# A change to a kernel

A Trainium2 kernel in raw Bass for eight cores. Each change is traced through the code before it is run; then its result is given, and at the end why.

## The kernel

This version passes the check below. Parts that the changes do not touch are left out, as marked.

~~~python
from contextlib import ExitStack
import concourse.bass as bass
import numpy as np
from concourse import mybir
F32 = mybir.dt.float32
F32R = mybir.dt.float32r
I32 = mybir.dt.int32
ALU = mybir.AluOpType
ACT = mybir.ActivationFunctionType
AX_X = mybir.AxisListType.X
CORES = 8
P = 128
C, L = 512, 1024
CH = C // P
HEADS = 8
HD = C // HEADS
PAIRS = HEADS // 2
HALF = 512
SC = L // P
UNITS = PAIRS * SC
# ... lines 21 to 24 left out
HI, LO = 0, 1
ALL_PASSES = (0, 1, 2)
SPLITS = ((HI, HI), (LO, HI), (HI, LO))
Q_SCALE = HD ** -0.5
NF4 = (-1.0, -0.6961928009986877, -0.5250730514526367, -0.39491748809814453, -0.28444138169288635,
       -0.18477343022823334, -0.09105003625154495, 0.0, 0.07958029955625534, 0.16093020141124725,
# ... lines 31 to 93 stand in the diff
            w_kv, w_q, w_out, w_ffn, qidx, scales, b_k1, b_v1, vectors1, consts, out):
    with ExitStack() as ctx:
        def sem(name):
            return ctx.enter_context(nc.semaphore(name))
# ... lines 98 to 100 left out
        def place(name, at, shape, dt=F32):
            size = int(np.prod(shape[1:])) * 4
            assert at * KB + size <= room, (name, at * KB + size, room)
            return nc.alloc_sbuf_tensor_at(name, shape, dt, offset=base + int(at * KB))
# ... lines 105 to 110 left out
        wkv_raw = place("wkv_raw", 32, [P, CH, 2 * C])
# ... lines 112 to 118 left out
        nf4_w = place("nf4_w", 72, [P, CH, C])
# ... lines 120 to 122 left out
        m1 = place("m1", 80, [P, 2, CH, C], F32R)
        scaled = place("scaled", 80, [P, 4, HALF])
# ... lines 125 to 135 stand in the diff
        raw_p = place("raw_p", 160, [P, CH, C])
        raw_qk = place("raw_qk", 176, [P, PAIRS, CH, 2 * P])
        a_sb = place("a_sb", 160, [P, 2, CH, L], F32R)
        a_whole = place("a_whole", 176, [P, CH, L])
# ... lines 140 to 146 stand in the diff
        bv1_rows = place("bv1_rows", 195, [P, C])
        ctx_sb = place("ctx_sb", 197, [P, PAIRS, P])
        k_max_run = place("k_max_run", 199, [P, C])
        bv0_rows = place("bv0_rows", 201, [P, C])
        total = place("total", 201, [P, HALF])
        w_total = [total, place("w_total1", 188, [P, HALF])]
# ... lines 153 to 156 left out
        MEAN_OF, ONES, IDENT = range(3)
        small_at = [205.0]
        def small(name, shape):
            at = small_at[0]
            small_at[0] += -(-int(np.prod(shape[1:])) * 4 // 32) * 32 / KB
            return place(name, at, shape)
        bias0 = small("bias0", [P, 5, CH])
        BQ, BK, BP, GW, GB = range(5)
        bias1 = small("bias1", [P, 2, CH])
        BQ1, BO1 = range(2)
        bq_scaled = small("bq_scaled", [P, CH])
# ... lines 168 to 174 stand in the diff
         k_inv, m_bias, ob) = (small(n, [P, CH]) for n in (
             "g_mean", "dev", "dev2", "spread", "g_var", "g_rstd", "g_scale", "g_tmp", "g_shift", "wl_sum", "wl_mean",
             "wq_sum", "wq_mean", "k_max", "k_inv", "m_bias", "ob"))
        var_eps = small("var_eps", [P, 4, 4])
        rstd = small("rstd", [P, 4, 4])
        vec_split = place("vec_split", small_at[0], [P, 2, 4], F32R)
        s_ps = [ctx.enter_context(nc.psum_tensor(f"scores{h}", [P, L], F32)) for h in range(2)]
        pv_ps = ctx.enter_context(nc.psum_tensor("pv_ps", [P, L], F32))
        fill_ps = [ctx.enter_context(nc.psum_tensor(f"fill{i}", [P, HALF], F32)) for i in range(2)]
        tile_ps = [fill_ps[0][:, :], fill_ps[1][:, :], pv_ps[:, 0:HALF], pv_ps[:, HALF:L]]
# ... lines 185 to 192 left out
        const_loaded, x_loaded, qk_loaded = sem("const_loaded"), [[sem(f"x_loaded{i}{h}") for h in range(2)] for i in range(CH)], [
            sem(f"qk_loaded{i}") for i in range(PAIRS)]
        wv_loaded, bv0_loaded, wp_loaded, const1_loaded = (sem(n) for n in (
            "wv_loaded", "bv0_loaded", "wp_loaded", "const1_loaded"))
        nf4_q_loaded, nf4_scale_loaded, wkv_loaded, rows1_loaded = (sem(n) for n in (
# ... lines 198 to 204 stand in the diff
        qk_hi, qk_split, wv_hi, wv_split, wp_hi, wp_split = (sem(n) for n in (
            "wqk_hi", "wqk_split", "wv_hi", "wv_split", "wp_hi", "wp_split"))
        ready = {k: sem(f"{k}_tile_ready") for k in ("QK", "V", "W")}
        evacuated = {k: sem(f"{k}_tile_evacuated") for k in ("QK", "V", "W")}
# ... lines 209 to 214 stand in the diff
        nf4_lined, nf4_folded, nf4_scaled, nf4_zero_set = (sem(n) for n in ("nf4_lined", "nf4_folded", "nf4_scaled", "nf4_zero_set"))
        w_summed, wkv_hi, wkv_split = (sem(n) for n in ("w_summed", "wkv_hi", "wkv_split"))
        made = {k: sem(f"l1_{k}_made") for k in ("H", "K", "V", "WF", "M", "A", "O", "Y")}
        left = {k: sem(f"l1_{k}_left_psum") for k in ("H", "K", "V", "WF", "M", "A", "O", "Y")}
        t_hi, t_lo, t2_ready, t2_hi, t2_lo = (sem(n) for n in ("t_hi", "t_lo", "t2_ready", "t2_hi", "t2_lo"))
# ... lines 220 to 234 left out
        mb_made, mb_left, ob_made, ob_ready, biased = (sem(n) for n in ("mb_made", "mb_left", "ob_made", "ob_ready", "biased"))
        scaled_ready, stored = sem("scaled_ready"), sem("stored")
        def cols(half):
            return slice(half * HALF, (half + 1) * HALF)
        def tile_count(t):
# ... lines 240 to 256 stand in the diff
            sp.dma_start(gmat[:, :], group_mean).then_inc(const_loaded, 16)
            sp.dma_start(bias0[:, :, :], vectors0).then_inc(const_loaded, 16)
            sp.dma_start(raw_qk[:, 0, :, :], w_qk[:, 0, :, :]).then_inc(qk_loaded[0], 16)
            sp.dma_start(raw_v[:, :, :], w_v).then_inc(wv_loaded, 16)
            sp.dma_start(bv0_rows[:, :], b_v0.partition_broadcast(P)).then_inc(bv0_loaded, 16)
            for pair in range(1, PAIRS):
                sp.dma_start(raw_qk[:, pair, :, :], w_qk[:, pair, :, :]).then_inc(qk_loaded[pair], 16)
            sp.dma_start(cst[:, :, :], consts).then_inc(const1_loaded, 16)
            sp.dma_start(bias1[:, :, :], vectors1).then_inc(const1_loaded, 16)
            sp.wait_ge(xn_hi, 8)
# ... lines 267 to 284 stand in the diff
            sp.wait_ge(nf4_folded, NF4_TOTAL)
            sp.dma_start(bk_rows[:, :], b_k1.partition_broadcast(P)).then_inc(rows1_loaded, 16)
            sp.dma_start(bv1_rows[:, :], b_v1.partition_broadcast(P)).then_inc(rows1_loaded, 16)
            sp.wait_ge(wkv_split, CH)
            sp.dma_start(wffn_raw[:, :, :], w_ffn).then_inc(wffn_loaded, 16)
# ... lines 290 to 300 left out
        def _(pe):
            def split_product(out_ps, stationary, moving, steps=None, before_chunk=None):
                all_steps = [(c, a, m) for c in range(CH) for a, m in SPLITS]
                chunk = None
                for k in steps or range(len(all_steps)):
# ... lines 306 to 309 left out
                    mm = pe.matmul(out_ps, stationary(a, c), moving(m, c), start=(k == 0), stop=(k == len(all_steps) - 1))
                return mm
# ... lines 312 to 320 stand in the diff
                        pe.wait_ge(xn_hi, CH * half + c + 1)
                        if 2 in passes:
                            pe.wait_ge(xn_lo[c % 2], 2 * half + c // 2 + 1)
                if t[0] in "QK":
                    kind, pair, half = t
                    pe.wait_ge(qk_split, 2 * pair + (1 if kind == "Q" else 2))
                    n = 0 if kind == "Q" else P
                    mm = split_product(bank, lambda a, c: wqk[pair][:, a, c, n:n + P],
                                       lambda m, c: xn[:, m, c, cols(half)], steps, lambda c: input_ready(c, half))
                elif t[0] == "V":
                    s = t[1]
                    pe.wait_ge(wv_split, CH)
                    mm = split_product(bank, lambda a, c: xn[:, a, c, s * P:(s + 1) * P], lambda m, c: wv[:, m, c, :], steps,
                                       lambda c: input_ready(c, s // 4))
                else:
                    pe.wait_ge(w_summed, 3 * (t[1] + 1))
                    pe.wait_ge(const1_loaded, 32)
# ... lines 338 to 367 stand in the diff
                if n >= 4:
                    kind, j = MAIN[n - 4]
                    pe.wait_ge(left[kind], j + 1)
                return main_ps[MAIN_BANK[t]]
            def projection(j, chunks):
# ... lines 373 to 382 stand in the diff
                                   lambda m, c: a_sb[:, m, c, cols(half)], [3 * c + n for c in chunks for n in range(3)],
                                   lambda c: pe.wait_ge(a_done, 2 * c + half + 1) if c < CH - 1 else pe.wait_ge(a_last, half + 1))
                if CH - 1 in chunks:
                    mm.then_inc(made["H"], 1)
# ... lines 387 to 391 left out
            for _ in range(WARM_UP):
                pe.matmul(pv_ps[:, HALF:HALF + P], gmat[:, :], gmat[:, :], start=True, stop=True)
            for c in range(CH):
                for passes in ((0, 1), (2,)):
                    for t in PROLOGUE[:2]:
# ... lines 397 to 418 stand in the diff
                    pe.wait_ge(centred, CH * job)
                pe.matmul(rows_ps, cst[:, MEAN_OF, :], totals[job % 2][:, :], start=True, stop=True).then_inc(mean_ready, 1)
            def variance(job):
                pe.wait_ge(sq_total_ready, job + 1)
                for n in range(4):
                    mm = pe.matmul(var_ps[:, job, n:n + 1], totals[job % 2][:, n * P:(n + 1) * P], cst[:, MEAN_OF, 0:1], start=True, stop=True)
# ... lines 425 to 492 left out
            def ffn_out(j, chunks):
# ... lines 494 to 497 left out
                if j < 7:
                    mm = split_product(bank, lambda a, c: wf[:, a, c, o * P:(o + 1) * P], lambda m, c: t2_split[:, m, c, cols(half)],
                                       steps_of(chunks), lambda c: pe.wait_ge(t2_lo, CH * half + c + 1))
                    if CH - 1 in chunks:
                        mm.then_inc(made["Y"], 1)
                else:
                    pe.wait_ge(centred, CH * 4)
                    for ps, part in zip(last_ps, LAST_PARTS):
# ... lines 506 to 515 stand in the diff
            for j in range(4, 8):
                projection(j, FIRST)
                if j == 5:
                    mean(0)
                projection(j, SECOND)
# ... lines 521 to 576 left out
        def _(act):
            def split_qk_weights(pair):
                act.wait_ge(qk_loaded[pair], 16)
                for n, scale in ((0, Q_SCALE), (P, 1.0)):
                    nc.scalar.activation(wqk[pair][:, HI, :, n:n + P], raw_qk[:, pair, :, n:n + P], ACT.Copy, scale=scale)\
                        .then_inc(qk_hi, 1)
            def qk_tile(t):
# ... lines 584 to 603 stand in the diff
                    act.wait_ge(wp_split, CH)
# ... lines 605 to 611 stand in the diff
            def attention_hi_of_raw(pair):
                for half in range(2):
                    act.wait_ge(a_raw, 2 * pair + half + 1)
                    nc.scalar.activation(a_sb[:, HI, pair, cols(half)], a_whole[:, pair, cols(half)], ACT.Copy).then_inc(a_hi, 1)
            split_qk_weights(0)
            act.wait_ge(gn_chain, 10)
            for n in range(8):
                half, c = n // CH, n % CH
                nc.scalar.activation(xn[:, HI, c, cols(half)], x_in[:, c, cols(half)], ACT.Identity, scale=g_scale[:, c:c + 1],
                                     bias=g_shift[:, c:c + 1]).then_inc(xn_hi, 1)
            act.wait_ge(wv_loaded, 16)
            for c in range(0, CH, 2):
                nc.scalar.activation(wv[:, HI, c:c + 2, :], raw_v[:, c:c + 2, :], ACT.Copy).then_inc(wv_hi, 2)
# ... lines 625 to 646 stand in the diff
                for c in W_HI.get(k, ()):
                    act.wait_ge(ready["QK"], 16)
                    act.wait_ge(evacuated["W"], CH + c + 1)
                    nc.scalar.activation(wkv[:, HI, c, :], wkv_raw[:, c, :], ACT.Copy).then_inc(wkv_hi, 1)
            attention_hi(PAIRS - 1)
# ... lines 652 to 715 left out
        def _(dve):
            def split_qk_weights(pair):
                for n in range(2):
                    dve.wait_ge(qk_hi, 2 * pair + n + 1)
                    at = slice(n * P, (n + 1) * P)
                    hi, lo, raw = wqk[pair][:, HI, :, at].bitcast(F32), wqk[pair][:, LO, :, at], raw_qk[:, pair, :, at]
                    nc.vector.scalar_tensor_tensor(out=lo, in0=raw, scalar=(Q_SCALE, 1.0)[n], in1=hi, op0=ALU.mult,
                                                   op1=ALU.subtract).then_inc(qk_split, 1)
# ... lines 724 to 747 stand in the diff
                    if t[0] == "V":
# ... lines 749 to 758 stand in the diff
                    dve.wait_ge(nf4_zero_set, 1)
                table = nf4_w[:, c, :]
                upper = nf4_line[:, NF4_SLOT[1], :]
                if j == PIECES - 1:
                    dve.wait_ge(nf4_folded, step)
                    nc.vector.scalar_tensor_tensor(out=table, in0=table, scalar=0.0, in1=upper, op0=ALU.min, op1=ALU.add)\
                        .then_inc(nf4_folded, 1)
                    return
                first, part = NF4_LINES[j + 1]
                line = nf4_line[:, NF4_SLOT[j + 1], :]
                dve.wait_ge(nf4_lined, PIECES * c + j + 2)
                if part == "B":
                    if j > 0:
                        dve.wait_ge(nf4_folded, step - 1)
                    before = nf4_zero[:, 0:1].to_broadcast([P, C]) if j == 0 else upper
                    ins = nc.vector.scalar_tensor_tensor(out=upper, in0=line, scalar=NF4[first], in1=before, op0=ALU.add, op1=ALU.max)
                else:
                    if j > 1:
# ... lines 777 to 797 stand in the diff
            for i in range(CH):
# ... lines 799 to 802 left out
                ins = nc.vector.bn_aggr(mv[:, i, :], st[:, i, :, :])
# ... lines 804 to 823 left out
            for half in range(2):
                for c in range(CH):
                    nc.vector.tensor_scalar(xn_scaled[:, c, cols(half)], x_in[:, c, cols(half)], g_scale[:, c:c + 1],
                                            g_shift[:, c:c + 1], ALU.mult, ALU.add).then_inc(x_scaled, 1)
                    if c % 2 == 1:
                        dve.wait_ge(x_scaled, CH * half + c)
                        dve.wait_ge(xn_hi, CH * half + c)
                        nc.vector.tensor_tensor(xn[:, LO, c - 1, cols(half)], xn_scaled[:, c - 1, cols(half)], xn[:, HI, c - 1, cols(half)].bitcast(F32), ALU.subtract)\
# ... lines 832 to 854 stand in the diff
                nc.vector.tensor_tensor(a_sb[:, LO, PAIRS - 1, cols(half)], pv_ps[:, cols(half)],
                                        a_sb[:, HI, PAIRS - 1, cols(half)].bitcast(F32), ALU.subtract).then_inc(a_last, 1)
# ... lines 857 to 899 left out
                nc.vector.scalar_tensor_tensor(out=ke[:, n, :], in0=main_ps[MAIN_BANK["K", n]], scalar=rstd[:, n // 4, n % 4:n % 4 + 1],
                                               in1=bk_rows[:, :], op0=ALU.mult, op1=ALU.add).then_inc(left["K"], 1)
# ... lines 902 to 1081 left out
        def _(pool):
# ... lines 1083 to 1097 left out
            def attention_lo(pair, half):
                pool.wait_ge(a_hi, 2 * pair + half + 1)
                nc.gpsimd.tensor_tensor(a_sb[:, LO, pair, cols(half)], a_whole[:, pair, cols(half)],
                                        a_sb[:, HI, pair, cols(half)].bitcast(F32), ALU.subtract).then_inc(a_done, 1)
            def nf4_line_of(step):
                c, j = step // PIECES, step % PIECES
                first, slope = NF4_LINES[j][0], NF4_SLOPE[j]
                if NF4_LINES[j] == (6, "A"):
                    first = 7
                if step == 0:
                    pool.wait_ge(nf4_q_loaded, 16)
                if j == 1 and c > 0:
                    pool.wait_ge(nf4_folded, PIECES * c)
                elif 2 <= j <= 4 and c > 0:
                    pool.wait_ge(nf4_folded, PIECES * (c - 1) + j + 3)
                elif j > 4:
                    pool.wait_ge(nf4_folded, PIECES * c + j - 3)
                dst = nf4_w[:, c, :] if NF4_SLOT[j] is None else nf4_line[:, NF4_SLOT[j], :]
                nc.gpsimd.tensor_scalar(dst, nf4_q[:, c, :], -float(first), slope, ALU.add, ALU.mult).then_inc(nf4_lined, 1)
            def w_lo(c):
# ... lines 1118 to 1142 stand in the diff
                half, buffer, before = job % 2, totals[job % 2], 4 * (job // 2) + (2 if squares else 0)
                if squares:
# ... lines 1145 to 1194 left out
def kernel(**inputs):
# ... lines 1196 to 1225 left out
        "vectors1": columns(b1[:C], a["L1_attn_b_out"]),
        "consts": np.stack([np.full((P, P), 1 / C, np.float32), np.ones((P, P), np.float32), np.eye(P, dtype=np.float32)], axis=1),
# ... lines 1228 to 1234 stand in the diff
    r = run_bass_kernel_spmd(nc, in_maps, core_ids=list(range(CORES)))
    y = np.stack([r.results[core]["out_0"] for core in range(CORES)])
    return np.ascontiguousarray(y.transpose(0, 2, 1, 3)).reshape(CORES, C, 32, 32)
~~~

## The check

Each version is built for the chip and then run in the instruction-level simulator with its race detector on. The run must end, and the outputs must be finite and agree with the reference within bounds. A version can fail by a data race, a semaphore race, a deadlock, NaN or inf, wrong values, a read of memory that it has not written, or a refusal by the build. The simulator fills memory that was never written with NaN and refuses most reads of bytes that still belong to an earlier tile.

## Change 1, to the kernel above

~~~diff
--- before.py
+++ after.py
@@ -31,63 +31,67 @@
        0.24611230194568634, 0.33791524171829224, 0.44070982933044434, 0.5626170039176941,
        0.7229568362236023, 1.0)
 QK_ORDER = [("K", 0, 0), ("Q", 0, 0), ("Q", 0, 1), ("K", 0, 1)]
-QK_ORDER += [(kind, pair, half) for pair in range(1, PAIRS) for half in range(2) for kind in ("Q", "K")]
+QK_ORDER += [(kind, pair, half) for pair in range(1, PAIRS) for kind in ("Q", "K") for half in range(2)]
 FIRST, SECOND, WHOLE = (0, 1), (2, 3), (0, 1, 2, 3)
+DUOS = UNITS // 2
 PROLOGUE = QK_ORDER[:4] + [("V", 0)]
 FILL = {
-    0: [(("V", 1), WHOLE), (("V", 2), WHOLE)],
-    1: [(("V", 3), WHOLE), (("V", 4), WHOLE)],
-    2: [(("V", 5), WHOLE), (("V", 6), WHOLE)],
-    3: [(("V", 7), WHOLE), (("Q", 1, 0), WHOLE)],
-    4: [(("K", 1, 0), WHOLE)],
-    5: [(("Q", 1, 1), FIRST)],
-    6: [(("Q", 1, 1), SECOND)],
-    7: [(("K", 1, 1), FIRST)],
-    8: [(("K", 1, 1), SECOND)],
+    0: ([("Q", 1, 0), ("V", 1)], [("V", 2)]),
+    1: ([("Q", 1, 1), ("V", 3)], [("V", 4)]),
+    2: ([("K", 1, 0), ("V", 5)], [("V", 6)]),
+    3: ([("V", 7)], []),
 }
-for _n, _tile in enumerate(QK_ORDER[8:]):
-    FILL[9 + 2 * _n] = [(_tile, FIRST)]
-    FILL[10 + 2 * _n] = [(_tile, SECOND)]
-W_MEAN_AT = (25, 26)
-for _half, _k in enumerate(W_MEAN_AT):
-    FILL[_k] = [(("W", _half), WHOLE)]
-FILL_USERS = [(t, n % 4) for n, t in enumerate(PROLOGUE)]
-_full = len(PROLOGUE)
-for _k in sorted(FILL):
-    for _t, _chunks in FILL[_k]:
-        if _t[0] == "W":
-            FILL_USERS.append((_t, 1 - FILL_USERS[-1][1]))
-        elif 0 in _chunks:
-            FILL_USERS.append((_t, _full % 2))
-            _full += 1
-FILL_BANK = dict(FILL_USERS)
-def fill_bank_user_before(tile):
-    n = [t for t, _ in FILL_USERS].index(tile)
-    earlier = [t for t, bank in FILL_USERS[:n] if bank == FILL_BANK[tile]]
+for _n, _tile in enumerate(QK_ORDER[7:]):
+    FILL[4 + _n] = ([_tile], [])
+FILL[13] = ([("W", 0), ("W", 1)], [])
+EARLY_H = {14: [(0, (0, 1))], 15: [(0, (2,)), (1, (0, 1))]}
+def pv_banks(pair):
+    return (0, 1) if pair % 2 == 0 else (2, 3)
+BANK_USERS = list(zip(PROLOGUE, (0, 1, 2, 3, 0)))
+_turn = 0
+for _duo in range(DUOS):
+    _first, _second = FILL.get(_duo, ([], []))
+    for _k in (2 * _duo - 1, 2 * _duo):
+        _pair = max(_k, 0) // SC
+        if _k == 2 * _duo - 1:
+            _free = pv_banks(1 - _pair % 2)
+            if _k % SC == SC - 1:
+                _turn = 1
+            for _tile in _first + _second:
+                BANK_USERS.append((_tile, _free[_turn]))
+                _turn = 1 - _turn
+        if _k >= 0 and _k % SC == 0:
+            for _half in range(2):
+                BANK_USERS.append((("PV", _pair, _half), pv_banks(_pair)[_half]))
+            _turn = 0
+BANK = dict(BANK_USERS)
+def bank_user_before(user):
+    n = [t for t, _ in BANK_USERS].index(user)
+    earlier = [t for t, bank in BANK_USERS[:n] if bank == BANK[user]]
     return earlier[-1] if earlier else None
-def finished(k, place):
-    return [t for t, chunks in FILL.get(k, [])[place:place + 1] if CH - 1 in chunks]
+def tiles_of(kind, duo, place):
+    return [t for t in FILL.get(duo, ([], []))[place] if (t[0] == "V") == (kind == "V") and t[0] != "W"]
 NF4_LINES = ((6, "A"), (8, "B"), (4, "A"), (10, "B"), (2, "A"), (12, "B"), (0, "A"), (14, "B"))
 NF4_SLOT = (None, 3, 0, 1, 2, 0, 1, 2)
 PIECES = len(NF4_LINES)
 NF4_SLOPE = tuple(float(np.float32(NF4[first + 1] - NF4[first])) for first, _ in NF4_LINES)
 NF4_TOTAL = PIECES * CH
-NF4_PER_UNIT, NF4_FIRST_UNIT = 2, 5
+NF4_PER_UNIT, NF4_FIRST_UNIT = 2, 10
 def nf4_steps(k):
     at = (k - NF4_FIRST_UNIT) * NF4_PER_UNIT
     return range(max(at, 0), max(0, min(at + NF4_PER_UNIT, NF4_TOTAL)))
 def nf4_folds(k):
     at = (k - NF4_FIRST_UNIT - 1) * NF4_PER_UNIT - 1
     return range(max(at, 0), max(0, min(at + NF4_PER_UNIT, NF4_TOTAL)))
-W_SUM = {11: [(0, 1)], 13: [(0, 2)], 15: [(0, 3)], 17: [(1, 1)], 19: [(1, 2)], 21: [(1, 3)]}
+W_SUM = {13 + 2 * n: (n // 3, n % 3 + 1) for n in range(6)}
 W_CENTRE = {26: [(0, 0), (0, 1)], 27: [(0, 2), (0, 3)], 28: [(1, 0), (1, 1)], 29: [(1, 2), (1, 3)]}
 W_HI = {29: (0,), 30: (1,), 31: (2, 3)}
-EARLY_H = {29: 0, 30: 1}
 WP_LO = {4 + c: c for c in range(CH)}
 MAIN = ([("H", j) for j in range(8)] + [("K", n) for n in range(SC)] + [("V", n) for n in range(SC)]
         + [("WF", 0), ("WF", 1)] + [("M", p) for p in range(PAIRS)] + [("WF", 2), ("WF", 3)]
         + [("A", c) for c in range(CH)] + [("O", j) for j in range(8)] + [("Y", j) for j in range(8)])
 MAIN_BANK = {t: n % 4 for n, t in enumerate(MAIN)}
+DEEP = 3
 LAST_PARTS = (slice(0, HALF // 2), slice(HALF // 2, HALF))
 WARM_UP = 5
 def program(nc, x, w_qk, w_v, w_proj, b_v0, vectors0, group_mean,
@@ -125,11 +129,12 @@
         diag = place("diag", 92, [P, 2, 4, P], F32R)
         kk = place("kk", 96, [P, 2, 2, L], F32R)
         qq = place("qq", 112, [P, 2, 2, L], F32R)
+        qk_side = {"K": kk, "Q": qq}
         t_split = place("t_split", 96, [P, 2, CH, L], F32R)
         v_sb = place("v_sb", 128, [P, SC, C])
         raw_v = place("raw_v", 128, [P, CH, C])
         tok = place("tok", 128, [P, CH, L])
-        probs = place("probs", 144, [P, 2, 2, L])
+        probs = [place(f"probs{n}", at, [P, 2, L]) for n, at in enumerate((144, 152, 208))]
         ke = place("ke", 144, [P, SC, C])
         a_mat = place("a_mat", 144, [P, 2, CH, C], F32R)
         x_in = place("x_in", 160, [P, CH, L])
@@ -140,7 +145,7 @@
         wffn = place("wffn", 160, [P, 2, CH, C], F32R)
         wlora = place("wlora", 176, [P, 2, CH, C], F32R)
         t2_split = place("t2_split", 160, [P, 2, CH, L], F32R)
-        vs = place("vs", 192, [P, 2, 2 * HD])
+        vs = place("vs", 216, [P, 2, 2, 2 * HD])
         ones = place("ones", 192, [P, P], F32R)
         nf4_line = place("nf4_line", 193, [P, 4, C])
         bk_rows = place("bk_rows", 193, [P, C])
@@ -168,7 +173,9 @@
         neg_half = small("neg_half", [P, CH])
         nf4_zero = small("nf4_zero", [P, 1])
         nf4_scale = small("nf4_scale", [P, CH, C // NF4_BLOCK])
-        neg_max, row_sum, inv_sum = (small(n, [P, 2, 2]) for n in ("neg_max", "row_sum", "inv_sum"))
+        neg_max, max_shift, half_weight, row_sum, weighed_sum, factor = (small(n, [P, DEEP, 2, 2]) for n in (
+            "neg_max", "max_shift", "half_weight", "row_sum", "weighed_sum", "factor"))
+        joint_max, sum_both, inv_sum = (small(n, [P, DEEP, 2]) for n in ("joint_max", "sum_both", "inv_sum"))
         st = small("st", [P, CH, 2, 6])
         mv = small("mv", [P, CH, 2])
         (g_mean, dev, dev2, spread, g_var, g_rstd, g_scale, g_tmp, g_shift, wl_sum, wl_mean, wq_sum, wq_mean, k_max,
@@ -198,7 +205,6 @@
             "nf4_q_loaded", "nf4_scale_loaded", "wkv_loaded", "rows1_loaded"))
         res_loaded = [sem(f"res_loaded{i}") for i in range(CH)]
         wq_loaded, wffn_loaded, wo_loaded = sem("wq_loaded"), sem("wffn_loaded"), sem("wo_loaded")
-        k_copied = [sem(f"k_copied{h}") for h in range(2)]
         const_made, stats_done, gn_chain, gn_tile = sem("const_made"), sem("stats_done"), sem("gn_chain"), sem("gn_tile")
         gn_power, x_scaled, xn_hi = sem("gn_power"), sem("x_scaled"), sem("xn_hi")
         xn_lo = [sem("xn_lo_dve"), sem("xn_lo_pool")]
@@ -209,6 +215,8 @@
         qk_tile_hi = sem("qk_tile_hi")
         scores_ready, max_ready, exp_done = ([sem(f"{n}{h}") for h in range(2)] for n in (
             "scores_ready", "max_ready", "exp_done"))
+        max_joined, shift_ready, weight_ready, sums_weighed, sum_ready, factor_ready = (sem(n) for n in (
+            "max_joined", "shift_ready", "weight_ready", "sums_weighed", "sum_ready", "factor_ready"))
         inv_ready, vs_ready, pv_done, a_raw, a_hi, a_done = (sem(n) for n in (
             "inv_ready", "vs_ready", "pv_done", "a_raw", "a_hi", "a_done"))
         a_last = sem("a_last")
@@ -240,17 +248,14 @@
             if t[0] in "QK":
                 return "QK", QK_ORDER.index(t) + 1
             return t[0], t[1] + 1
-        def left_fill_bank(t):
-            kind, n = tile_count(t)
+        def left_bank(user):
+            if user[0] == "PV":
+                return a_raw, 2 * user[1] + user[2] + 1
+            kind, n = tile_count(user)
             return evacuated[kind], n * (CH if kind == "W" else 1)
         block = ctx.enter_context(nc.Block())
         @block.sync
         def _(sp):
-            def copy_k(pair, half):
-                sp.wait_ge(evacuated["QK"], tile_count(("K", pair, half))[1])
-                c = cols(half)
-                sp.dma_start(kk[64:128, 0, :, c].bitcast(F32), kk[0:64, 0, :, c].bitcast(F32)).then_inc(k_copied[half], 16)
-                sp.dma_start(kk[0:64, 1, :, c].bitcast(F32), kk[64:128, 1, :, c].bitcast(F32)).then_inc(k_copied[half], 16)
             for i in range(CH):
                 for half in range(2):
                     sp.dma_start(x_in[:, i, cols(half)], x[:, i, cols(half)]).then_inc(x_loaded[i][half], 16)
@@ -267,18 +272,11 @@
             sp.wait_ge(xn_lo[0], 4)
             sp.wait_ge(xn_lo[1], 4)
             sp.dma_start(raw_p[:, :, :], w_proj).then_inc(wp_loaded, 16)
-            copy_k(0, 0)
-            copy_k(0, 1)
             sp.wait_ge(ready["V"], SC)
             sp.dma_start(nf4_q[:, :, :], qidx).then_inc(nf4_q_loaded, 16)
             sp.dma_start(nf4_scale[:, :, :], scales).then_inc(nf4_scale_loaded, 16)
-            copy_k(1, 0)
-            copy_k(1, 1)
             sp.wait_ge(ready["QK"], 8)
             sp.dma_start(wkv_raw[:, :, :], w_kv).then_inc(wkv_loaded, 16)
-            for pair in range(2, PAIRS):
-                for half in range(2):
-                    copy_k(pair, half)
             sp.wait_ge(ready["QK"], 16)
             for i in range(CH):
                 sp.dma_start(x_res[:, i, :], x[:, i, :]).then_inc(res_loaded[i], 16)
@@ -312,9 +310,9 @@
             def steps_of(chunks, passes=ALL_PASSES):
                 return [len(SPLITS) * c + n for c in chunks for n in passes]
             def fill_tile(t, chunks, passes=ALL_PASSES):
-                bank = tile_ps[FILL_BANK[t]]
-                if 0 in chunks and 0 in passes and (before := fill_bank_user_before(t)):
-                    pe.wait_ge(*left_fill_bank(before))
+                bank = tile_ps[BANK[t]]
+                if 0 in chunks and 0 in passes and (before := bank_user_before(t)):
+                    pe.wait_ge(*left_bank(before))
                 steps = steps_of(chunks, passes)
                 def input_ready(c, half):
                     if t in PROLOGUE:
@@ -338,30 +336,29 @@
                     mm = pe.matmul(bank, cst[:, MEAN_OF, :], w_total[t[1]][:, :], start=True, stop=True)
                 if CH - 1 in chunks and 2 in passes:
                     mm.then_inc(ready[tile_count(t)[0]], 1)
-            def scores(k, h):
+            def scores(k):
                 pair, s = k // SC, k % SC
-                if s == 0 and h == 0:
-                    pe.wait_ge(evacuated["QK"], tile_count(("Q", pair, 1))[1])
-                if s % 4 == 0 and h == 0:
-                    pe.wait_ge(k_copied[s // 4], 32 * (pair + 1))
-                if k > 0:
-                    pe.wait_ge(exp_done[h], k)
+                if s % 4 == 0:
+                    pe.wait_ge(evacuated["QK"], max(tile_count(("Q", pair, 1))[1], tile_count(("K", pair, s // 4))[1]))
                 for half in range(2):
-                    for part in (HI, LO):
-                        mm = pe.matmul(s_ps[h][:, cols(half)], kk[:, h, part, s * P:(s + 1) * P], qq[:, pair % 2, h, cols(half)],
-                                       start=(part == HI), stop=(part == LO))
-                mm.then_inc(scores_ready[h], 1)
+                    if k > 0:
+                        pe.wait_ge(exp_done[half], 2 * k)
+                    for n, (a, m) in enumerate(SPLITS):
+                        for h in range(2):
+                            rows = slice(HD * h, HD * (h + 1))
+                            mm = pe.matmul(s_ps[half][:, cols(h)], kk[rows, pair % 2, a, s * P:(s + 1) * P],
+                                           qq[rows, pair % 2, m, cols(half)], start=(n == 0), stop=(n == len(SPLITS) - 1))
+                    mm.then_inc(scores_ready[half], 1)
             def values(k):
                 pair, s = k // SC, k % SC
-                pe.wait_ge(vs_ready, k + 1)
                 for half in range(2):
-                    if k == 0:
-                        pe.wait_ge(evacuated["QK"], 4)
-                    elif s == 0:
-                        pe.wait_ge(a_raw, 2 * (pair - 1) + half + 1)
+                    bank = pv_banks(pair)[half]
+                    if s == 0:
+                        pe.wait_ge(*left_bank(bank_user_before(("PV", pair, half))))
+                    pe.wait_ge(vs_ready, 2 * k + half + 1)
                     for h in range(2):
-                        mm = pe.matmul(pv_ps[64 * h:64 * h + 64, cols(half)], vs[:, k % 2, h * HD:(h + 1) * HD],
-                                       probs[:, k % 2, h, cols(half)], start=(s == 0), stop=(s == SC - 1))
+                        mm = pe.matmul(tile_ps[bank][64 * h:64 * h + 64, :], vs[:, k % 2, half, h * HD:(h + 1) * HD],
+                                       probs[k % DEEP][:, h, cols(half)], start=(s == 0), stop=(s == SC - 1))
                 mm.then_inc(pv_done, 1)
             def main_bank(t):
                 n = MAIN.index(t)
@@ -373,10 +370,10 @@
                 o, half = j % CH, j // CH
                 if 0 in chunks:
                     if j < 2:
-                        last = [t for t, bank in FILL_USERS if bank == j][-1]
-                        pe.wait_ge(*left_fill_bank(last))
+                        last = [t for t, bank in BANK_USERS if bank == j][-1]
+                        pe.wait_ge(*left_bank(last))
                     elif j < 4:
-                        pe.wait_ge(exp_done[0], UNITS)
+                        pe.wait_ge(exp_done[0], 2 * UNITS)
                     main_bank(("H", j))
                     pe.wait_ge(wp_split, CH)
                 mm = split_product(main_ps[MAIN_BANK["H", j]], lambda a, c: wp[:, a, c, o * P:(o + 1) * P],
@@ -397,22 +394,23 @@
                         fill_tile(t, [c], passes)
             for t in PROLOGUE[2:]:
                 fill_tile(t, WHOLE)
-            for k in range(UNITS):
-                fill = FILL.get(k, [])
-                scores(k, 0)
-                for t, chunks in fill[:1]:
-                    fill_tile(t, chunks)
-                if k in EARLY_H:
-                    projection(0, [EARLY_H[k]])
-                scores(k, 1)
-                if k > 0:
-                    values(k - 1)
-                for t, chunks in fill[1:]:
-                    fill_tile(t, chunks)
+            for duo in range(DUOS):
+                first, second = FILL.get(duo, ([], []))
+                scores(2 * duo)
+                for t in first:
+                    fill_tile(t, WHOLE)
+                for j, chunks in EARLY_H.get(duo, ()):
+                    projection(j, chunks)
+                scores(2 * duo + 1)
+                for t in second:
+                    fill_tile(t, WHOLE)
+                if duo > 0:
+                    values(2 * duo - 1)
+                values(2 * duo)
             def mean(job):
                 pe.wait_ge(total_ready, job + 1)
                 if job == 0:
-                    pe.wait_ge(exp_done[1], UNITS)
+                    pe.wait_ge(exp_done[1], 2 * UNITS)
                 elif job == 2:
                     pe.wait_ge(rows_copied, 2)
                 else:
@@ -506,10 +504,9 @@
                         split_product(ps, lambda a, c: wf[:, a, c, o * P:(o + 1) * P],
                                       lambda m, c: t2_split[:, m, c, cols(half)][:, part]).then_inc(made["Y"], 1)
             early = range(CH - 1)
-            projection(0, [2])
-            projection(1, early)
+            projection(1, [2])
+            projection(2, early)
             values(UNITS - 1)
-            projection(2, early)
             projection(3, early)
             for j in range(4):
                 projection(j, [CH - 1])
@@ -584,20 +581,11 @@
                 kind, pair, half = t
                 n = QK_ORDER.index(t)
                 act.wait_ge(ready["QK"], n + 1)
-                ps = tile_ps[FILL_BANK[t]]
-                if kind == "K":
-                    if pair > 0:
-                        act.wait_ge(scores_ready[1], SC * (pair - 1) + 4 * (half + 1))
-                    dst = [kk[64 * h:64 * h + 64, h, HI, cols(half)] for h in range(2)]
-                    add = [bias0[64 * h:64 * h + 64, BK, pair:pair + 1] for h in range(2)]
-                else:
-                    if pair > 1:
-                        act.wait_ge(scores_ready[1], SC * (pair - 1))
-                    dst = [qq[64 * h:64 * h + 64, pair % 2, h, cols(half)] for h in range(2)]
-                    add = [bq_scaled[64 * h:64 * h + 64, pair:pair + 1] for h in range(2)]
-                for h in range(2):
-                    ins = nc.scalar.activation(dst[h], ps[64 * h:64 * h + 64, :], ACT.Identity, bias=add[h])
-                ins.then_inc(qk_tile_hi, 1)
+                ps = tile_ps[BANK[t]]
+                if pair > 1:
+                    act.wait_ge(scores_ready[-1], SC * (pair - 1))
+                add = bias0[:, BK, pair:pair + 1] if kind == "K" else bq_scaled[:, pair:pair + 1]
+                nc.scalar.activation(qk_side[kind][:, pair % 2, HI, cols(half)], ps, ACT.Identity, bias=add).then_inc(qk_tile_hi, 1)
             def attention_hi(pair):
                 act.wait_ge(pv_done, SC * (pair + 1))
                 if pair == 0:
@@ -605,7 +593,7 @@
                     act.wait_ge(qk_split, 2 * PAIRS)
                 if pair < PAIRS - 1:
                     for half in range(2):
-                        nc.scalar.activation(a_whole[:, pair, cols(half)], pv_ps[:, cols(half)], ACT.Copy).then_inc(a_raw, 1)
+                        nc.scalar.activation(a_whole[:, pair, cols(half)], tile_ps[pv_banks(pair)[half]], ACT.Copy).then_inc(a_raw, 1)
                 else:
                     for half in range(2):
                         nc.scalar.activation(a_sb[:, HI, pair, cols(half)], pv_ps[:, cols(half)], ACT.Copy).then_inc(a_hi, 1)
@@ -625,22 +613,32 @@
             act.wait_ge(const_made, 2)
             for t in PROLOGUE[:4]:
                 qk_tile(t)
+            def exponentials(k, half, h):
+                act.wait_ge(max_ready[half], k + 1)
+                if k >= DEEP:
+                    act.wait_ge(pv_done, k - DEEP + 1)
+                at = k % DEEP
+                nc.scalar.activation(probs[at][:, h, cols(half)], s_ps[half][:, cols(h)], ACT.Exp, bias=neg_max[:, at, half, h:h + 1],
+                                     accum_out=row_sum[:, at, half, h:h + 1]).then_inc(exp_done[half], 1)
+            def half_weights(k):
+                act.wait_ge(shift_ready, k + 1)
+                at = k % DEEP
+                nc.scalar.activation(half_weight[:, at, :, :], max_shift[:, at, :, :], ACT.Exp).then_inc(weight_ready, 1)
             for k in range(UNITS):
-                for h in range(2):
-                    act.wait_ge(max_ready[h], k + 1)
-                    if k >= 2:
-                        act.wait_ge(pv_done, k - 1)
-                    nc.scalar.activation(probs[:, k % 2, h, :], s_ps[h][:, :], ACT.Exp, bias=neg_max[:, k % 2, h:h + 1],
-                                         accum_out=row_sum[:, k % 2, h:h + 1]).then_inc(exp_done[h], 1)
-                    if h == 1 and k % SC == 0 and k > 0:
-                        attention_hi(k // SC - 1)
-                    for t in finished(k, h):
-                        if t[0] in "QK":
-                            qk_tile(t)
+                exponentials(k, 0, 0)
+                exponentials(k, 0, 1)
+                exponentials(k, 1, 0)
+                half_weights(k)
+                exponentials(k, 1, 1)
+                if k % 2 == 0:
+                    for t in tiles_of("QK", k // 2, 0):
+                        qk_tile(t)
                 if k % SC == 1 and k > SC:
+                    attention_hi(k // SC - 1)
+                if k % SC == 2 and k > SC:
                     attention_hi_of_raw(k // SC - 1)
-                if k < 3:
-                    split_qk_weights(k + 1)
+                if k in (0, 2, 4):
+                    split_qk_weights(k // 2 + 1)
                 elif k == 3:
                     act.wait_ge(wp_loaded, 16)
                     nc.scalar.activation(wp[:, HI, :, :], raw_p[:, :, :], ACT.Copy).then_inc(wp_hi, 1)
@@ -724,24 +722,19 @@
             def qk_tile(t):
                 kind, pair, half = t
                 dve.wait_ge(qk_tile_hi, QK_ORDER.index(t) + 1)
-                ps = tile_ps[FILL_BANK[t]]
-                for h in range(2):
-                    rows, other = slice(64 * h, 64 * h + 64), slice(64 - 64 * h, 128 - 64 * h)
-                    if kind == "K":
-                        hi, dst, add = kk[rows, h, HI, cols(half)], kk[rows, h, LO, cols(half)], bias0[rows, BK, pair:pair + 1]
-                    else:
-                        hi, dst = qq[rows, pair % 2, h, cols(half)], qq[other, pair % 2, h, cols(half)]
-                        add = bq_scaled[rows, pair:pair + 1]
-                    ins = nc.vector.scalar_tensor_tensor(out=dst, in0=ps[rows, :], scalar=add, in1=hi.bitcast(F32),
-                                                         op0=ALU.add, op1=ALU.subtract)
-                ins.then_inc(evacuated["QK"], 1)
+                ps = tile_ps[BANK[t]]
+                side = qk_side[kind]
+                add = bias0[:, BK, pair:pair + 1] if kind == "K" else bq_scaled[:, pair:pair + 1]
+                nc.vector.scalar_tensor_tensor(out=side[:, pair % 2, LO, cols(half)], in0=ps, scalar=add,
+                                               in1=side[:, pair % 2, HI, cols(half)].bitcast(F32), op0=ALU.add, op1=ALU.subtract)\
+                    .then_inc(evacuated["QK"], 1)
             def v_tile(t):
                 s = t[1]
                 dve.wait_ge(ready["V"], s + 1)
                 if s == 0:
                     dve.wait_ge(bv0_loaded, 16)
                     dve.wait_ge(wv_split, CH)
-                nc.vector.tensor_tensor(v_sb[:, s, :], tile_ps[FILL_BANK[t]], bv0_rows[:, :], ALU.add)\
+                nc.vector.tensor_tensor(v_sb[:, s, :], tile_ps[BANK[t]], bv0_rows[:, :], ALU.add)\
                     .then_inc(evacuated["V"], 1)
             def evacuate(tiles):
                 for t in tiles:
@@ -749,10 +742,18 @@
                         v_tile(t)
                     elif t[0] in "QK":
                         qk_tile(t)
-            def maximum(k, h):
-                dve.wait_ge(scores_ready[h], k + 1)
-                nc.vector.tensor_reduce(neg_max[:, k % 2, h:h + 1], s_ps[h][:, :], AX_X, ALU.max, negate=True)\
-                    .then_inc(max_ready[h], 1)
+            def maximum(k, half):
+                dve.wait_ge(scores_ready[half], k + 1)
+                nc.vector.tensor_reduce(neg_max[:, k % DEEP, half, :], s_ps[half][:, :].rearrange("p (h n) -> p h n", h=2), AX_X,
+                                        ALU.max, negate=True).then_inc(max_ready[half], 1)
+            def joint_maximum(k):
+                dve.wait_ge(max_ready[0], k + 1)
+                dve.wait_ge(max_ready[1], k + 1)
+                at = k % DEEP
+                nc.vector.tensor_tensor(joint_max[:, at, :], neg_max[:, at, 0, :], neg_max[:, at, 1, :], ALU.min).then_inc(max_joined, 1)
+            def reciprocal_sum(k):
+                dve.wait_ge(sum_ready, k + 1)
+                nc.vector.reciprocal(inv_sum[:, k % DEEP, :], sum_both[:, k % DEEP, :]).then_inc(inv_ready, 1)
             def nf4_fold(step):
                 c, j = step // PIECES, step % PIECES
                 if step == 0:
@@ -777,21 +778,10 @@
                         dve.wait_ge(nf4_folded, step - 1)
                     ins = nc.vector.scalar_tensor_tensor(out=table, in0=line, scalar=NF4[first], in1=table, op0=ALU.add, op1=ALU.min)
                 ins.then_inc(nf4_folded, 1)
-            def w_sum(half, c):
-                if c == 1:
-                    dve.wait_ge(wkv_loaded, 16)
-                    if half == 0:
-                        dve.wait_ge(evacuated["V"], SC)
-                    else:
-                        dve.wait_ge(qk_split, 2 * PAIRS)
-                else:
-                    dve.wait_ge(w_summed, 3 * half + c - 1)
-                nc.vector.tensor_tensor(w_total[half][:, :], wkv_raw[:, 0, cols(half)] if c == 1 else w_total[half][:, :],
-                                        wkv_raw[:, c, cols(half)], ALU.add).then_inc(w_summed, 1)
             def w_centre(half, c):
                 dve.wait_ge(ready["W"], half + 1)
                 part = wkv_raw[:, c, cols(half)]
-                nc.vector.tensor_tensor(part, part, tile_ps[FILL_BANK["W", half]], ALU.subtract)\
+                nc.vector.tensor_tensor(part, part, tile_ps[BANK["W", half]], ALU.subtract)\
                     .then_inc(evacuated["W"], 1)
             nc.vector.memset(neg_half[:, :], -0.5).then_inc(const_made, 1)
             nc.vector.memset(nf4_zero[:, :], 0.0).then_inc(nf4_zero_set, 1)
@@ -832,23 +822,22 @@
                             .then_inc(xn_lo[0], 1)
             evacuate(PROLOGUE)
             for k in range(UNITS):
+                duo, place = k // 2, k % 2
                 maximum(k, 0)
+                if k > 0:
+                    reciprocal_sum(k - 1)
                 maximum(k, 1)
-                evacuate(finished(k, 0))
+                joint_maximum(k)
+                if place == 1:
+                    evacuate(tiles_of("QK", duo, 0))
+                evacuate(tiles_of("V", duo, place))
                 for step in nf4_folds(k):
                     nf4_fold(step)
-                for half, c in W_SUM.get(k, ()):
-                    w_sum(half, c)
                 for half, c in W_CENTRE.get(k, ()):
                     w_centre(half, c)
-                for h in range(2):
-                    dve.wait_ge(exp_done[h], k + 1)
-                if k >= 2:
-                    dve.wait_ge(vs_ready, k - 1)
-                nc.vector.reciprocal(inv_sum[:, k % 2, :], row_sum[:, k % 2, :]).then_inc(inv_ready, 1)
-                evacuate(finished(k, 1))
-                if k < 3:
-                    split_qk_weights(k + 1)
+                if k in (0, 2, 4):
+                    split_qk_weights(k // 2 + 1)
+            reciprocal_sum(UNITS - 1)
             for half in range(2):
                 dve.wait_ge(a_hi, 2 * (PAIRS - 1) + half + 1)
                 dve.wait_ge(ready["W"], 2)
@@ -1118,25 +1107,60 @@
                 pool.wait_ge(wkv_hi, c + 1)
                 nc.gpsimd.tensor_tensor(wkv[:, LO, c, :], wkv_raw[:, c, :], wkv[:, HI, c, :].bitcast(F32), ALU.subtract)\
                     .then_inc(wkv_split, 1)
-            for k in range(UNITS):
-                pair, s = k // SC, k % SC
+            def shifts(k):
+                pool.wait_ge(max_joined, k + 1)
+                at = k % DEEP
+                nc.gpsimd.tensor_tensor(max_shift[:, at, :, :], joint_max[:, at, :].unsqueeze(1).to_broadcast([P, 2, 2]),
+                                        neg_max[:, at, :, :], ALU.subtract).then_inc(shift_ready, 1)
+            def scaled_values(k):
+                pair, s, at = k // SC, k % SC, k % DEEP
+                for half in range(2):
+                    pool.wait_ge(exp_done[half], 2 * k + 2)
+                pool.wait_ge(weight_ready, k + 1)
+                nc.gpsimd.tensor_tensor(weighed_sum[:, at, :, :], half_weight[:, at, :, :], row_sum[:, at, :, :], ALU.mult)\
+                    .then_inc(sums_weighed, 1)
+                pool.wait_ge(sums_weighed, k + 1)
+                nc.gpsimd.tensor_tensor(sum_both[:, at, :], weighed_sum[:, at, 0, :], weighed_sum[:, at, 1, :], ALU.add)\
+                    .then_inc(sum_ready, 1)
                 pool.wait_ge(inv_ready, k + 1)
+                nc.gpsimd.tensor_tensor(factor[:, at, :, :], half_weight[:, at, :, :],
+                                        inv_sum[:, at, :].unsqueeze(1).to_broadcast([P, 2, 2]), ALU.mult).then_inc(factor_ready, 1)
+                pool.wait_ge(factor_ready, k + 1)
                 if pair == 0:
                     pool.wait_ge(evacuated["V"], s + 1)
                 if k >= 2:
                     pool.wait_ge(pv_done, k - 1)
-                nc.gpsimd.tensor_tensor(vs[:, k % 2, :].rearrange("p (h d) -> p h d", h=2),
-                                        v_sb[:, s, pair * P:(pair + 1) * P].rearrange("p (h d) -> p h d", h=2),
-                                        inv_sum[:, k % 2, :].unsqueeze(2).to_broadcast([P, 2, HD]), ALU.mult).then_inc(vs_ready, 1)
+                for half in range(2):
+                    nc.gpsimd.tensor_tensor(vs[:, k % 2, half, :].rearrange("p (h d) -> p h d", h=2),
+                                            v_sb[:, s, pair * P:(pair + 1) * P].rearrange("p (h d) -> p h d", h=2),
+                                            factor[:, at, half, :].unsqueeze(2).to_broadcast([P, 2, HD]), ALU.mult).then_inc(vs_ready, 1)
+            def w_sum(half, c):
+                if c == 1:
+                    pool.wait_ge(wkv_loaded, 16)
+                    if half == 0:
+                        pool.wait_ge(evacuated["V"], SC)
+                    else:
+                        pool.wait_ge(qk_split, 2 * PAIRS)
+                else:
+                    pool.wait_ge(w_summed, 3 * half + c - 1)
+                nc.gpsimd.tensor_tensor(w_total[half][:, :], wkv_raw[:, 0, cols(half)] if c == 1 else w_total[half][:, :],
+                                        wkv_raw[:, c, cols(half)], ALU.add).then_inc(w_summed, 1)
+            for k in range(UNITS):
+                if k > 0:
+                    scaled_values(k - 1)
+                shifts(k)
                 for step in nf4_steps(k):
                     nf4_line_of(step)
+                if k in W_SUM:
+                    w_sum(*W_SUM[k])
                 if k in WP_LO:
                     c = WP_LO[k]
                     pool.wait_ge(wp_hi, 1)
                     nc.gpsimd.tensor_tensor(wp[:, LO, c, :], raw_p[:, c, :], wp[:, HI, c, :].bitcast(F32), ALU.subtract)\
                         .then_inc(wp_split, 1)
-                if k > SC and k % SC in (3, 4):
-                    attention_lo(k // SC - 1, k % SC - 3)
+                if k > SC and k % SC in (4, 6):
+                    attention_lo(k // SC - 1, k % SC // 2 - 2)
+            scaled_values(UNITS - 1)
             for c in range(CH - 1):
                 w_lo(c)
             def add_chunk(job, squares, c):
@@ -1228,7 +1252,7 @@
     }
     shared = {f"in_{k}": np.ascontiguousarray(v) for k, v in shared.items()}
     in_maps = [{"in_x": chunked(images[core]), **shared} for core in range(CORES)]
-    nc = bacc.Bacc("TRN2", target_bir_lowering=False)
+    nc = bacc.Bacc("TRN2", target_bir_lowering=False, dynamic_dma_scratch_size=1024)
     args = [nc.dram_tensor(k, v.shape, mybir.dt.from_np(v.dtype), kind="ExternalInput").ap() for k, v in in_maps[0].items()]
     args.append(nc.dram_tensor("out_0", (P, CH, L), F32, kind="ExternalOutput").ap())
     program(nc, *args)
~~~

### Trace

1. The diff, hunk by hunk.
   - Head: new `QK_ORDER`, `FILL` by duo, `BANK_USERS`, `NF4_FIRST_UNIT` 5 to 10, `W_SUM`, `EARLY_H`, `DEEP = 3`.
   - SBUF: `probs` becomes three 8 KiB buffers at 144, 152 and 208. `vs` moves to 216. `kk`/`qq` are indexed by pair parity. Small tensors grow.
   - Semaphores: `k_copied` goes. `max_joined`, `shift_ready`, `weight_ready`, `sums_weighed`, `sum_ready` and `factor_ready` come.
   - Sync: the `copy_k` DMAs go.
   - PE: `scores(k)` runs per query half with three split passes. `values` uses `pv_banks`. The loop runs by duo.
   - ACT: single-op `qk_tile`, per-half exponentials, `half_weights`; weight splits at units 0, 2, 4.
   - DVE: grouped maximum, `joint_maximum`, `reciprocal_sum(k - 1)`, `evacuate` by place; splits at units 0, 2, 4.
   - Pool: `shifts`, `scaled_values`, `w_sum`, nf4 lines from unit 10.
   - Host: `dynamic_dma_scratch_size=1024`.

2. Space. Do the small tensors reach `probs2` at 208? From 205, rounded to 32 bytes: bias0 96, bias1 32, bq_scaled 32, neg_half 32, nf4_zero 32, and nf4_scale (block size is left out; 128 if the block is 64). Then six of [3,2,2] 384, three of [3,2] 96, st 192, mv 32, seventeen of [P,CH] 544, var_eps and rstd 128, vec_split 32. The sum is 1760 bytes, below 3072. `vs` is 2*2*128*4 = 2 KiB and ends at 218. The definition of `room` is left out. The Trainium skill's SBUF page gives 224 KiB active less the DMA-descriptor scratch, so with 1 KiB of scratch 218 is plausible.

3. Scores. `s_ps[half]` has two banks, one per head: rows 0–63 write `cols(0)` and rows 64–127 write `cols(1)`. The skill's PSUM page forbids two row tiles in one bank, and here they land in different banks. PE rewrites half `half` only after `pe.wait_ge(exp_done[half], 2 * k)`, which covers both exponentials of unit k-1; each of those waited on `max_ready`. This closes.

4. Softmax arithmetic. `neg_max` is -m per half and `joint_max` is the min of those, -m_all. `max_shift` = joint - neg = m_half - m_all, which is at most 0, and its Exp weights both sums and factors. The values agree with a softmax over both halves.

5. Banks at duo 0. `_k = -1` gives `_pair = 0`, `_free = (2, 3)` and `_turn = 1`, since -1 % 8 = 7. Q(1,0) takes bank 3, V1 bank 2, V2 bank 3. Bank 3's earlier user is K(0,1) of the prologue, whose evacuation is in `evacuate(PROLOGUE)`. The bank wait is met.

6. Inputs of Q(1,0). Who provides them, and when? PE runs `scores(0)`, then `for t in first: fill_tile(t, WHOLE)` with first = [Q(1,0), V1]. Q(1,0) executes `pe.wait_ge(qk_split, 2 * pair + 1)`, that is 3. `qk_split` rises in DVE's `split_qk_weights`, two per pair. Pair 0 gives 2. Pair 1 comes from `if k in (0, 2, 4): split_qk_weights(k // 2 + 1)` at the end of DVE unit 0.

7. Does DVE reach the end of unit 0? Its order there is maximum(0,0), maximum(0,1), joint_maximum(0), then `evacuate(tiles_of("V", duo, place))` with duo 0 and place 0. That list is the V tiles of `FILL[0][0]`, namely V1. `v_tile` executes `dve.wait_ge(ready["V"], 2)`. The prologue's V0 gives 1, and the second increment comes from PE's V1. On PE, V1 stands behind Q(1,0). So PE waits for `qk_split` 3, DVE waits for `ready["V"]` 2, and each is behind the other on an in-order queue.

8. Could an omitted prologue line do pair 1's split early on DVE? The split waits `dve.wait_ge(qk_hi, 2 * pair + n + 1)`, which is 3 for pair 1. ACT raises `qk_hi` to 3 in its own `split_qk_weights(1)` after the unit 0 exponentials, and those need DVE's `max_ready`. A DVE split of pair 1 ahead of the unit loop would therefore block as well. The cycle holds whichever way the hidden lines run. In the old order `FILL[0]` held only V tiles and Q(1,0) came at unit 3, so this wait was already met.

9. Nf4 pipeline, taken as if duo 0 had passed. Pool unit 14 has steps 8 and 9. Step 9 is c=1, j=1 and waits `pool.wait_ge(nf4_folded, PIECES * c)`, 8. DVE folds: unit 11 {0}, 12 {1,2}, 13 {3,4}, 14 {5,6}, 15 {7,8}. After unit 14 the count is 7. In unit 15 DVE first runs `reciprocal_sum(14)`, which waits `sum_ready` 15. Pool raises that in `scaled_values(14)`, at the start of its unit 15, behind step 9. This is a second cycle. Formerly Pool's `vs` of a unit came before its nf4 lines, and DVE's folds came before the reciprocal, so the fold was reachable.

10. Other places, briefly.
   - `w_total1` at 188–190 lies over raw_qk pair 3; `pool.wait_ge(qk_split, 2 * PAIRS)` guards it.
   - `wkv_raw` loads after `ready["QK"]` 8, which still covers exactly pairs 0 and 1 in the new order.
   - `probs[k % DEEP]` is reused only after `pv_done` k-2, which covers unit k-3.
   - `kk` and `qq` for pair 2 overwrite pair 0 after `scores_ready[-1]` reaches 8.

11. Weighing. No build refusal appears in the printed lines. No race is visible in the prologue or in the first scores and maxima. The PE/DVE cycle at unit 0 depends on no timing: both queues block on every schedule. The nf4 cycle at unit 14 would follow if the first were absent. The forecast is a deadlock in the first duo, with PE held at `qk_split` 3 and DVE at `ready["V"]` 2.

Verdict before the run: it deadlocks (chance of passing: 2 in 100).

### Result

The version deadlocked.

~~~text
DeadlockException: Deadlock detected!
simulate(): machine quiescent with 49 timeline(s) still parked — deadlock:
  core 0 I-170: parked on SemWait { wait: SyncWait { sync_type: semaphore, id: 144, ant_name: Some("V_tile_ready"), wait_mode: sem_ge_imm, wait_value: Some(8), wait_reg: None }, receive_overhead_ns: 0 }
  core 0 I-2216: parked on SemWait { wait: SyncWait { sync_type: semaphore, id: 143, ant_name: Some("QK_tile_ready"), wait_mode: sem_ge_imm, wait_value: Some(5), wait_reg: None }, receive_overhead_ns: 8 }
  core 0 I-2944: parked on SemWait { wait: SyncWait { sync_type: semaphore, id: 144, ant_name: Some("V_tile_ready"), wait_mode: sem_ge_imm, wait_value: Some(2), wait_reg: None }, receive_overhead_ns: 7 }
[cut]
~~~

## Trying a fix

Steps 6 and 7 found DVE's `V_tile_ready` 2; step 9 found the nf4 cycle behind it. ACT's line, `QK_tile_ready` 5, adds a leg: `qk_tile` of Q(1,0) precedes `split_qk_weights(1)`. Both engines must split pair 1 first. SP's 8 only follows; the message is cut.

~~~diff
--- before.py
+++ after.py
@@ -631,4 +631,6 @@
                 half_weights(k)
                 exponentials(k, 1, 1)
+                if k == 0:
+                    split_qk_weights(1)
                 if k % 2 == 0:
                     for t in tiles_of("QK", k // 2, 0):
@@ -638,5 +640,5 @@
                 if k % SC == 2 and k > SC:
                     attention_hi_of_raw(k // SC - 1)
-                if k in (0, 2, 4):
+                if k in (2, 4):
                     split_qk_weights(k // 2 + 1)
                 elif k == 3:
@@ -825,8 +827,8 @@
                 duo, place = k // 2, k % 2
                 maximum(k, 0)
-                if k > 0:
-                    reciprocal_sum(k - 1)
                 maximum(k, 1)
                 joint_maximum(k)
+                if k == 0:
+                    split_qk_weights(1)
                 if place == 1:
                     evacuate(tiles_of("QK", duo, 0))
@@ -834,7 +836,9 @@
                 for step in nf4_folds(k):
                     nf4_fold(step)
+                if k > 0:
+                    reciprocal_sum(k - 1)
                 for half, c in W_CENTRE.get(k, ()):
                     w_centre(half, c)
-                if k in (0, 2, 4):
+                if k in (2, 4):
                     split_qk_weights(k // 2 + 1)
             reciprocal_sum(UNITS - 1)
~~~

Pair 1's split now needs only unit 0's exponentials, so `qk_split` 3 precedes Q(1,0) and V1. The fold of step 7 now precedes `reciprocal_sum(14)`, which frees Pool's step 9. The splits at units 2 and 4 must stay behind the reciprocal, because ACT's `half_weights` needs Pool's `shifts`, which follows `scaled_values(k - 1)`. No count changes. The remaining risk is a race or an overlap of `probs` or `vs` in left-out lines, so passing is likely but not certain. Chance of passing: 72 in 100.

The patched version passed the check.

The run ended without a deadlock, so the cycles named above, ACT's leg included, are gone together; no part of the patch was tested alone, and the patched version was not run on a chip. Q(1,0) stays first in duo 0. Given up: the reciprocal's place between the two maxima, and DVE now waits for ACT's split before V1. The forecast's "needs only unit 0's exponentials" is false: ACT also runs `half_weights(0)` first and waits `qk_loaded[1]`.

## Why change 1 failed

Each engine executes its own waits in order, so no input of Q(1,0) may stand behind a wait for that tile or for V1 behind it on PE. `fill_tile` sets the rule with `pe.wait_ge(qk_split, 2 * pair + 1)`. Before the change Q(1,0) came in unit 3, after pair 1's split at the end of unit 0.

The nf4 rule is similar: a Pool line of unit k that needs a DVE fold of unit k+1 must not hold back `sum_ready` k+1 if DVE waits for it before that fold. Formerly the folds came before the reciprocal, and its row sums came from ACT without Pool.

A chip would hang too: the missing increments lie behind the waits on in-order instruction streams, whatever the timing. Not run on a chip.

The trace in hindsight. The forecast was right. Steps 6 and 7 decided it. Step 8 names ACT's `split_qk_weights(1)` but leaves out the `qk_tile` wait before it, a second closed loop that would hold even with V1 ahead of Q(1,0). Step 2 rested on the unseen `room` and block size; no refusal stopped the build.

Step 9's nf4 cycle recounts correctly: step 9 falls in unit 14 and needs 8 folds, while 7 are done. No run reached it. The patched version lacks it, since DVE's unit 15 folds step 7 before `reciprocal_sum(14)`.

To carry over. When a fill schedule moves a tile earlier, list what each engine must do to produce its inputs, and check that none of that work stands behind a wait for this tile, or for a later tile on the same PE queue.
